# A change to a kernel

A Trainium2 kernel in raw Bass. Each change is traced through the code before it is run; then its result is given, and at the end why.

## The inputs

From the reference program:

~~~python
kernel_name = 'mk_decoder_postln_d1_seqx_r2_0c94f0'
~~~

The reference program's inputs, by name, type and shape:

~~~text
x: float32 [8, 1024, 512]
ctx_2048: float32 [8, 64, 1024]
mask_BxS2_if0: int32 [8, 64]
L0_attn_proj_mat: float32 [32, 128]
L0_attn_Wq: float32 [512, 512]
L0_attn_bq: float32 [512]
L0_attn_Wk: float32 [512, 512]
L0_attn_bk: float32 [512]
L0_attn_Wv: float32 [512, 512]
L0_attn_bv: float32 [512]
L0_attn_Wo: float32 [512, 512]
L0_attn_bo: float32 [512]
L0_xattn_W_in: float32 [512, 512]
L0_xattn_b_in: float32 [512]
L0_xattn_g_res: float32 [512]
L0_xattn_g_init: float32 [1024]
L0_ffn_weight: float32 [512, 512]
L0_ffn_bias: float32 [512]
~~~

## The kernel

This version passes the check below. Parts that the changes do not touch are left out, as marked.

~~~python
from contextlib import ExitStack
import numpy as np
import concourse.bass as bass
from concourse import mybir
from concourse.alu_op_type import AluOpType as ALU
F32 = mybir.dt.float32
F32R = mybir.dt.float32r
BF16 = mybir.dt.bfloat16
I32 = mybir.dt.int32
ACT = mybir.ActivationFunctionType
AX_X = mybir.AxisListType.X
P = 128
BATCH, SEQ, D = 8, 1024, 512
HEADS, DH, MAP = 16, 32, 128
PATCHES, DCTX = 64, 1024
KD = D // P
CHUNK = 512
TPC = CHUNK // P
CHUNKS = SEQ // CHUNK
HPG = P // DH
GROUPS = HEADS // HPG
UNIT = 1024
# ... lines 23 to 28 stand in the diff
RMS_EPS = 1e-5
ROUND = 12582912.0
TWO_PI = float(np.nextafter(np.float32(2 * np.pi), np.float32(0)))
HALF_PI = float(np.float32(np.pi / 2))
TURNS = 1.0 / (2 * np.pi * np.sqrt(DH))
BLOCK = 32
FP6_MAX = 7.5
SCALE_MIN = 1e-30
NBLK = D // BLOCK
FP6_ROUND = 1.5 * 2.0 ** 20
EXPONENT = 0x7F800000
MAGNITUDE = 0x7FFFFFFF
class Order:
    def __init__(self, steps, left):
# ... lines 43 to 57 stand in the diff
        assert self.n % depth == 0 and self.left % depth == 0
        return self.place(mode, step) % depth
def wait(eng, sem, value):
    if isinstance(value, int) and value <= 0:
        return
    eng.wait_ge(sem, value)
def attention_steps():
    K = lambda c, g: ("k", c, g)
    Q = lambda c, g: ("q", c, g)
    V = lambda c, t: ("v", c, t)
# ... lines 68 to 88 stand in the diff
    GEMM = ("k", "q", "v", "wo", "out", "kvt")
    order = Order([s for s in steps if s[0] in GEMM], left)
    hi_order = Order([s for s in steps if s[0] in ("k", "q", "out")], left)
    proj_of = lambda s: ("k" if s < KUNITS else "q", (s % KUNITS) // (2 * GROUPS), (s % (2 * GROUPS)) // 2)
    ctx = ExitStack()
    with ctx:
        sb = lambda name, shape, dt=F32: ctx.enter_context(nc.sbuf_tensor(name, shape, dt))
        ps = lambda name, shape: ctx.enter_context(nc.psum_tensor(name, shape, F32))
        sem = lambda name: ctx.enter_context(nc.semaphore(name))
# ... lines 98 to 101 left out
        bias = {"k": sb("bk_col", [P, GROUPS]), "q": sb("bq_col", [P, GROUPS])}
        bv_all = sb("bv_all", [P, D])
        bo_all = sb("bo_all", [P, D])
        ident = sb("ident", [P, P])
# ... lines 106 to 108 left out
        with ExitStack() as pre:
            stage = {m: pre.enter_context(nc.sbuf_tensor(f"w{m}_stage", [P, KD, D], F32)) for m in "kvqo"}
            pstage = pre.enter_context(nc.sbuf_tensor("proj_stage", [P, 2, MAP], F32))
            psem = lambda name: pre.enter_context(nc.semaphore(name))
# ... lines 113 to 117 left out
            def _(sp):
# ... lines 119 to 124 left out
            def _(act):
# ... lines 126 to 132 left out
            def _(dve):
# ... lines 134 to 149 left out
                dve.tensor_tensor(proj_lo[:], pstage[:], proj_hi[:].bitcast(F32), ALU.subtract).then_inc(lo_done, 1)
# ... lines 151 to 156 left out
        fold = sb("fold", [P, UNIT])
        feat = [sb(f"feat{r}", [P, 2, UNIT]) for r in range(3)]
        kv_rows = sb("kv_rows", [P, GROUPS, 2 * MAP])
        kv_cols = sb("kv_cols", [P, 2, D])
# ... lines 161 to 163 left out
        stats = sb("stats", [P, TPC, 6])
        moments = sb("moments", [P, TPC, 2])
# ... lines 166 to 168 left out
        kv_sum = ps("kv_sum", [P, GROUPS, 2 * MAP])
        bank = [ps(f"bank{r}", [P, D]) for r in range(2)]
        xt_loaded, x_loaded, stored = sem("xt_loaded"), sem("x_loaded"), sem("stored")
        split_hi, x_split = sem("split_hi"), sem("x_split")
        x_biased = sem("x_biased")
        product_done, bank_free, hi_ready = sem("product_done"), sem("bank_free"), sem("hi_ready")
        phase_ready, rounded, frac_ready, fold_ready = sem("phase_ready"), sem("rounded"), sem("frac_ready"), sem("fold_ready")
        feat_ready, feat_used = sem("feat_ready"), sem("feat_used")
        kv_saved = sem("kv_saved")
        summed, stats_done, moments_done = sem("summed"), sem("stats_done"), sem("moments_done")
        ln_step, ln_ready, normed_ready = sem("ln_step"), sem("ln_ready"), sem("normed_ready")
        xT_v = xT.rearrange("(k p) (c t) -> c p k t", p=P, t=CHUNK)
# ... lines 181 to 186 stand in the diff
        @block.sync
        def _(sp):
            def load_xt(k):
                wait(sp, x_split, k)
                sp.dma_start(xt_raw[:], xT_v[k]).then_inc(xt_loaded, 16)
            def load_x(k):
                wait(sp, stored, 16 * k)
# ... lines 194 to 216 left out
            batch(LAST, "tail")
        @block.gpsimd
        def _(pool):
            def split(i, c, mode):
# ... lines 221 to 227 stand in the diff
                pool.wait_ge(split_hi, k + 1)
                for n in range(KD):
                    last = pool.tensor_tensor(xt_lo[c][:, n, :], xt_raw[:, n, :], xt_hi[c][:, n, :].bitcast(F32), ALU.subtract)
                last.then_inc(x_split, 1)
# ... lines 232 to 237 left out
            def powers(k):
                var = moments[:, :, 1]
                shifted, rstd, vr, square, inv, scale = (ln[:, n, :] for n in range(6))
# ... lines 241 to 244 left out
                pool.wait_ge(moments_done, k + 1)
# ... lines 246 to 274 left out
        def _(pe):
# ... lines 276 to 280 left out
                return last
            def batch(i, mode):
                def freed(*places):
                    wait(pe, bank_free, i * order.n + max(places) + 1)
# ... lines 285 to 298 stand in the diff
                                lambda m: xt_hi[c][:, m, :], lambda m: xt_lo[c][:, m, :]).then_inc(product_done, 1)
                    elif kind == "v":
                        _, c, t = s
                        freed(n - 2)
                        rows = slice(t * P, t * P + P)
                        product(b[:], lambda m: xt_hi[c][:, m, rows], lambda m: xt_lo[c][:, m, rows],
# ... lines 305 to 313 stand in the diff
                            dst = phases[:, u % 2, a * HALF:(a + 1) * HALF]
                            if u < KUNITS:
                                tok = ((u % 2) * 2 + a // 2) * P
                                lhs = [st[:, a % 2, tok:tok + P]] * 2
# ... lines 318 to 322 left out
                            last = pe.matmul(dst, lhs[1], rhs[1], start=False, stop=True)
                        last.then_inc(phase_ready, 1)
                    elif kind == "kv":
# ... lines 326 to 332 stand in the diff
                        for t in range(2):
                            for h in range(HPG):
                                col = (HPG * g + h) * DH
                                last = pe.matmul(
                                    kv_sum[DH * h:DH * h + DH, g, :], v[c][:, 2 * pair + t, col:col + DH],
                                    f[:, :, t * D + h * MAP:t * D + h * MAP + MAP],
                                    start=(c == 0 and pair == 0 and t == 0 and g % 2 == 0),
# ... lines 340 to 357 stand in the diff
                                last = pe.matmul(b[DH * h:DH * h + DH, 0:HALF],
                                                 kv_cols[:, half, g * P + h * DH:g * P + h * DH + DH],
                                                 f[:, half, h * HALF:(h + 1) * HALF], start=(half == 0), stop=(half == 1))
# ... lines 361 to 367 stand in the diff
            batch(0, "first")
            with pe.Fori(1, LAST) as i:
                batch(i, "loop")
# ... lines 371 to 387 stand in the diff
            def batch(i, mode):
                for s in steps:
                    if not runs(mode, s):
# ... lines 391 to 413 stand in the diff
                        last.then_inc(hi_ready, 1)
                    elif kind == "out":
                        u = s[1]
                        b = bank[order.ring(mode, s, 2)]
                        c, g, half = (u - KUNITS) // (2 * GROUPS), (u // 2) % GROUPS, u % 2
                        act.wait_ge(product_done, order.at(i, mode, s) + 1)
                        act.activation(att_hi[:, g, half * HALF:(half + 1) * HALF], b[:, 0:HALF], ACT.Identity).then_inc(hi_ready, 1)
            batch(0, "first")
            with act.Fori(1, LAST) as i:
                batch(i, "loop")
            batch(LAST, "tail")
        @block.vector
        def _(dve):
            def batch(i, mode):
# ... lines 428 to 445 stand in the diff
                                          ALU.bitwise_and).then_inc(fold_ready, 1)
                    elif kind in ("k", "q"):
                        _, c, g = s
                        k = (0 if kind == "k" else CHUNKS * GROUPS) + c * GROUPS + g
                        st = stack[k % 2]
                        dve.wait_ge(hi_ready, hi_order.at(i, mode, s) + 1)
# ... lines 452 to 455 left out
                        last.then_inc(bank_free, 1)
                    elif kind == "v":
                        _, c, t = s
                        dve.wait_ge(product_done, n + 1)
                        if mode != "first":
# ... lines 461 to 471 stand in the diff
                        dve.wait_ge(hi_ready, hi_order.at(i, mode, s) + 1)
                        cols = slice(half * HALF, (half + 1) * HALF)
                        dve.tensor_tensor(att_lo[:, g, cols], b[:, 0:HALF], att_hi[:, g, cols].bitcast(F32),
# ... lines 475 to 487 stand in the diff
                        last.then_inc(stats_done, 1)
                        dve.wait_ge(stats_done, k + 1)
                        dve.tensor_scalar(counted[:], stats[:, 0, 0:1], 1.0, None, ALU.mult)
                        for t in range(TPC):
# ... lines 492 to 498 stand in the diff
                                                     ALU.subtract, ALU.mult)
                        last.then_inc(normed_ready, 1)
            batch(0, "first")
            with dve.Fori(1, LAST) as i:
                batch(i, "loop")
            batch(LAST, "tail")
PAIR = 2
TILES = range(PAIR)
PAIRS = BATCH * SEQ // (PAIR * P)
PPB = SEQ // (PAIR * P)
BODY_BATCHES = 2
BODY = BODY_BATCHES * PPB
BODIES = PAIRS // BODY
LIN, QUANT, BACK, FFN = 1, 2, 3, 4
RING = BODY
def slot_steps(s):
    new_batch = s % PPB == 0
    steps = [("select", s)] * new_batch
    steps += [("lin", s - LIN, t) for t in TILES]
    steps += [("turn", s, t) for t in TILES]
    steps += [("patch", s), ("count", s), ("choose", s), ("table", s)] * new_batch
    steps += [("scale", s - QUANT)]
# ... lines 521 to 527 stand in the diff
    GEMM = ("lin", "turn", "ffn", "back")
    every = [x for slot in slots for x in slot]
    left = {x for x in every if x[1] < 0}
    order = Order([x for x in every if x[0] in GEMM], left)
    hi_order = Order([x for x in every if x[0] in ("turn", "back")], left)
    ctx = ExitStack()
    with ctx:
        sb = lambda name, shape, dt=F32: ctx.enter_context(nc.sbuf_tensor(name, shape, dt))
        ps = lambda name, shape: ctx.enter_context(nc.psum_tensor(name, shape, F32))
        sem = lambda name: ctx.enter_context(nc.semaphore(name))
# ... lines 538 to 540 left out
        ident = sb("ident2", [P, P])
        decay_sb = sb("decay_sb", [PATCHES, P])
        places_sb = sb("places_sb", [PATCHES, SEQ])
        patch_of_row = sb("patch_of_row", [P, 1])
# ... lines 545 to 551 stand in the diff
        with ExitStack() as pre:
            pt = lambda name, shape, dt=F32: pre.enter_context(nc.sbuf_tensor(name, shape, dt))
            psem = lambda name: pre.enter_context(nc.semaphore(name))
# ... lines 555 to 562 left out
            own, wf_ready, lens_ready = psem("own_prep"), psem("wf_ready"), psem("lens_ready")
# ... lines 564 to 567 left out
            def _(sp):
# ... lines 569 to 572 left out
            def _(act):
# ... lines 574 to 578 left out
                for to, of in loads:
                    act.dma_start(to, of).then_inc(const_in, 16)
# ... lines 581 to 587 left out
            def _(dve):
                done = [0]
                def chain(instruction):
                    done[0] += 1
                    instruction.then_inc(own, 1)
# ... lines 593 to 599 stand in the diff
                wide = lambda a: a[:].unsqueeze(2).to_broadcast([P, KD * NBLK, BLOCK])
                chain(dve.tensor_reduce(wscale[:], blocks(wf_stage), AX_X, ALU.max, apply_absolute_value=True))
                chain(dve.tensor_scalar(wscale[:], wscale[:], 1.0 / FP6_MAX, SCALE_MIN, ALU.mult, ALU.max))
# ... lines 603 to 612 left out
                dve.tensor_tensor(blocks(wq), blocks(wq), wide(wscale), ALU.mult).then_inc(wf_ready, 1)
# ... lines 614 to 629 left out
            def _(pe):
# ... lines 631 to 638 left out
        xs = [sb(f"xs{r}", [P, PAIR, ROW]) for r in range(RING)]
        turn_hi = [sb(f"turn_hi{n}", [P, KD * P], F32R) for n in TILES]
        turn_lo = [sb(f"turn_lo{n}", [P, KD * P], F32R) for n in TILES]
        back_hi = [sb(f"back_hi{n}", [P, KD * P], F32R) for n in TILES]
        back_lo = [sb(f"back_lo{n}", [P, KD * P], F32R) for n in TILES]
        scaled = [sb(f"scaled{r}", [P, PAIR * D]) for r in range(2)]
        grid = sb("grid", [P, PAIR * D])
# ... lines 646 to 654 stand in the diff
        is_end = sb("is_end", [P, SEQ])
        ended = sb("ended", [P, SEQ])
        chosen = [sb(f"chosen{b}", [P, SEQ], F32R) for b in range(BODY_BATCHES)]
# ... lines 658 to 663 left out
        x_loaded = [sem(f"x2_loaded{r}") for r in range(RING)]
        stored = [sem(f"stored2_{r}") for r in range(RING)]
        context_in = sem("context_in")
        product_done, bank_free, hi_ready = sem("product2_done"), sem("bank2_free"), sem("hi2_ready")
        at_end_ready, summed, mean_square_ready, ctx_inv_ready = sem("at_end_ready"), sem("square_summed"), sem("mean_square_ready"), sem("ctx_inv_ready")
        patch_ready, counted, counts_read, ended_ready, clipped = sem("patch_ready"), sem("counted"), sem("counts_read"), sem("ended_ready"), sem("clipped")
# ... lines 670 to 676 stand in the diff
        def runs(mode, step):
            return step[1] < 0 if mode == "tail" else (mode == "loop" or step[1] >= 0)
        def place(mode, step):
            if step in order.full:
                return order.place(mode, step)
# ... lines 682 to 687 stand in the diff
            def body(i, mode):
                for s, _ in slots_of(mode):
                    if s % PPB == 0:
                        b = BODY_BATCHES * i + s // PPB
                        wait(sp, patch_ready, b)
                        sp.dma_start(context[:], ctx_in[b]).then_inc(context_in, 16)
                    if mode != "first":
                        sp.wait_ge(stored[s % RING], 16 * i)
                    sp.dma_start(xs[s % RING][:], normed_v[BODY * i + s]).then_inc(x_loaded[s % RING], 16)
# ... lines 697 to 700 left out
        def _(pool):
            wide = lambda a: a[:].unsqueeze(2).to_broadcast([P, PAIR * NBLK, BLOCK])
            blocks = lambda a: a[:].rearrange("p (b j) -> p b j", j=BLOCK)
            def body(i, mode):
                for s, steps in slots_of(mode):
                    for step in steps:
                        kind, k = step[0], step[1]
                        pair = BODY * i + k
# ... lines 709 to 711 left out
                        elif kind == "scale" and runs(mode, step):
                            pool.wait_ge(scale_ready, pair + 1)
                            if mode != "first" or k >= 2:
                                pool.wait_ge(product_done, i * order.n + place(mode, ("back", k - 2, PAIR - 1)) + 1)
                            for t in TILES:
                                rows = scaled[k % 2][:, t * D:(t + 1) * D].rearrange("p (b j) -> p b j", j=BLOCK)
                                of = xs[k % RING][:, t, 0:D].rearrange("p (b j) -> p b j", j=BLOCK)
                                by = inv[:, t * NBLK:(t + 1) * NBLK].unsqueeze(2).to_broadcast([P, NBLK, BLOCK])
# ... lines 720 to 728 stand in the diff
                                last = pool.tensor_tensor(xs[k % RING][:, t, 0:D], xs[k % RING][:, t, 0:D], bf_all[:], ALU.add)
                            last.then_inc(biased, 1)
            body(0, "first")
# ... lines 732 to 735 left out
        def _(pe):
# ... lines 737 to 743 left out
            def body(i, mode):
                def freed(*places):
                    wait(pe, bank_free, i * order.n + max(places) + 1)
                for step in (x for _, steps in slots_of(mode) for x in steps if runs(mode, x)):
# ... lines 748 to 754 left out
                    if kind == "turn":
                        pe.wait_ge(x_loaded[k % RING], 16 * (i + 1))
# ... lines 757 to 768 left out
                    elif kind == "count":
                        pe.wait_ge(at_end_ready, batch + 1)
                        wait(pe, counts_read, batch)
# ... lines 772 to 774 left out
                    elif kind == "table":
                        pe.wait_ge(patch_ready, batch + 1)
                        wait(pe, table_read, batch)
                        pe.matmul(table_sum[:], decay_sb[:], patch[:], start=True, stop=True).then_inc(table_done, 1)
                    elif kind == "back":
                        pe.wait_ge(d_ready, BODY * i + k + 1)
                        freed(last_use)
                        for m in range(KD):
                            at = t * D + m * P
                            last = pe.transpose(b[:, m * P:(m + 1) * P], scaled[k % 2][:, at:at + P], ident[:])
                        last.then_inc(product_done, 1)
                    elif kind == "ffn":
                        freed(last_use, place(mode, ("back", k, t)))
                        product(b[:], back_hi[t], back_lo[t], wf_hi, wf_lo, True).then_inc(product_done, 1)
# ... lines 789 to 793 left out
        def _(act):
            def store(i, k):
                pair = BODY * i + k
                act.wait_ge(normed3, PAIR * (pair + 1))
                act.dma_start(out_v[pair], xs[k % RING][:, :, 0:D]).then_inc(stored[k % RING], 16)
            def body(i, mode):
                for s, steps in slots_of(mode):
# ... lines 801 to 814 stand in the diff
                            continue
                        for t in TILES:
                            n = first + t
                            rows = xs[(s - lag) % RING][:, t, 0:D]
                            act.activation(rows, rows, ACT.Identity, scale=rstd[:, n:n + 1], bias=shift[:, n:n + 1]).then_inc(ready, 1)
# ... lines 820 to 827 left out
        def _(dve):
            def body(i, mode):
                for s, steps in slots_of(mode):
                    slot = BODY * i + s
                    for step in steps:
                        kind, k = step[0], step[1]
# ... lines 834 to 842 stand in the diff
                            b = bank[order.ring(mode, step, len(bank))]
                        if kind == "select":
                            dve.tensor_scalar(at_end[:], places_sb[:], ends[:, bass.ds(batch, 1)], None, ALU.is_equal).then_inc(at_end_ready, 1)
                            dve.wait_ge(context_in, 16 * (batch + 1))
                            dve.scalar_tensor_tensor(squares[:], context[:], 1.0, context[:], ALU.mult, ALU.mult,
                                                     accum_out=square_sum[:]).then_inc(summed, 1)
                            dve.wait_ge(summed, batch + 1)
                            dve.tensor_scalar(mean_square[:], square_sum[:], 1.0 / DCTX, RMS_EPS, ALU.mult, ALU.add).then_inc(mean_square_ready, 1)
                        elif kind == "lin":
# ... lines 852 to 858 stand in the diff
                            dve.tensor_tensor(lo[t][:], b[:], hi[t][:].bitcast(F32), ALU.subtract).then_inc(bank_free, 1)
                        elif kind == "patch":
                            dve.wait_ge(ctx_inv_ready, batch + 1)
                            dve.scalar_tensor_tensor(patch[:], context[:, 0:D], ctx_inv[:], g_init_all[:], ALU.mult, ALU.mult).then_inc(patch_ready, 1)
                        elif kind == "count":
# ... lines 864 to 866 left out
                            dve.tensor_tensor_scan(ended[:], is_end[:], is_end[:], 0.0, ALU.add, ALU.max).then_inc(ended_ready, 1)
                        elif kind == "choose":
                            dve.wait_ge(ended_ready, batch + 1)
                            dve.tensor_scalar(ended[:], ended[:], 1.0, 0.0, ALU.subtract, ALU.max).then_inc(clipped, 1)
                            dve.wait_ge(clipped, batch + 1)
                            dve.tensor_scalar(chosen[bb][:], ended[:], float(PATCHES - 1), patch_of_row[:, 0:1], ALU.min, ALU.is_equal).then_inc(chosen_ready, 1)
                        elif kind == "table":
                            dve.wait_ge(table_done, batch + 1)
                            dve.tensor_tensor(table[:], table_sum[:], b_in_all[:], ALU.add).then_inc(table_read, 1)
# ... lines 876 to 879 left out
                            dve.tensor_tensor(table_parts[bb][low, :], table[low, :], table_parts[bb][low, :].bitcast(F32), ALU.subtract).then_inc(table_ready, 1)
                        elif kind == "scale":
                            dve.wait_ge(normed2, PAIR * (pair + 1))
                            wait(dve, d_ready, pair)
                            dve.tensor_reduce(scale[:], xs[k % RING][:, :, 0:D].rearrange("p l (b j) -> p l b j", j=BLOCK), AX_X, ALU.max,
                                              apply_absolute_value=True).then_inc(peak_ready, 1)
                            dve.wait_ge(peak_ready, pair + 1)
                            dve.tensor_scalar(scale[:], scale[:], 1.0 / FP6_MAX, SCALE_MIN, ALU.mult, ALU.max).then_inc(scale_known, 1)
                            dve.wait_ge(scale_known, pair + 1)
                            dve.reciprocal(inv[:], scale[:]).then_inc(scale_ready, 1)
# ... lines 890 to 920 stand in the diff
                            dve.tensor_scalar(grid[:].bitcast(I32), y[:].bitcast(I32), EXPONENT, None, ALU.bitwise_and).then_inc(exponent_ready, 1)
                            dve.wait_ge(exponent_ready, pair + 1)
# ... lines 923 to 935 stand in the diff
            body(BODIES, "tail")
def _layout(inputs):
    a = {k: np.asarray(v) for k, v in inputs.items()}
# ... lines 939 to 942 left out
    back = np.arange(PATCHES)[None, :] - np.arange(PATCHES)[:, None]
# ... lines 944 to 969 left out
~~~

## The check

Each version is built for the chip and then run in the instruction-level simulator with its race detector on. The run must end, and the outputs must be finite and agree with the reference within bounds. A version can fail by a data race, a semaphore race, a deadlock, NaN or inf, wrong values, a read of memory that it has not written, or a refusal by the build. The simulator fills memory that was never written with NaN and refuses most reads of bytes that still belong to an earlier tile.

## Change 1, to the kernel above

~~~diff
--- before.py
+++ after.py
@@ -23,6 +23,7 @@
 HALF = UNIT // HPG
 KUNITS = CHUNKS * GROUPS * 2
 UNITS = 2 * KUNITS
+START = 24
 ROW = D + 1
 RMS_COL = D
 LN_EPS = 1e-5
@@ -43,15 +44,18 @@
         self.full = {s: n for n, s in enumerate(steps)}
         self.first = {s: n for n, s in enumerate(s for s in steps if s not in left)}
         self.tail = {s: n for n, s in enumerate(s for s in steps if s in left)}
-        self.n, self.left = len(steps), len(self.tail)
+        self.n, self.left, self.left_over = len(steps), len(self.tail), left
     def place(self, mode, step, back=0):
         if back:
+            assert self.first[step] == self.full[step] - self.left
             return self.full[step] - self.left - self.n
         if mode == "first":
             return self.first[step]
         if mode == "tail":
             return self.tail[step] - self.left
         return self.full[step] - self.left
+    def of(self, mode, step, by):
+        return self.place(mode, step, back=by in self.left_over and step not in self.left_over)
     def at(self, i, mode, step, back=0):
         return i * self.n + self.place(mode, step, back)
     def ring(self, mode, step, depth):
@@ -68,21 +72,27 @@
     W = lambda c, t: ("wo", c, t)
     kv = lambda u: ("kv", u)
     out = lambda u: ("out", u)
+    fold = lambda u: ("fold", u)
     after = {
-        0: [K(0, 1), V(0, 2)], 1: [V(0, 3)], 2: [K(0, 2), kv(0)], 3: [kv(1), W(1, 0)],
-        4: [K(0, 3), kv(2)], 5: [kv(3), W(1, 1)], 6: [K(1, 0), kv(4)], 7: [kv(5), V(1, 0), V(1, 1)],
-        8: [K(1, 1), kv(6), V(1, 2)], 9: [kv(7), V(1, 3)], 10: [K(1, 2), kv(8)],
-        11: [kv(9), W(1, 2)], 12: [K(1, 3), kv(10)], 13: [kv(11), W(1, 3), ("stats", 1)], 14: [Q(0, 0), kv(12)], 15: [kv(13)],
-        16: [Q(0, 1), kv(14), ("norm", 1)], 17: [kv(15), ("kvsave",)], 18: [Q(0, 2), ("kvt", 0), ("kvt", 1), out(16)],
-        19: [out(17)], 20: [Q(0, 3), out(18)], 21: [out(19)], 22: [Q(1, 0), out(20)], 23: [out(21)],
-        24: [Q(1, 1), out(22)], 25: [out(23)], 26: [Q(1, 2), W(0, 0), W(0, 1)],
-        27: [W(0, 2), W(0, 3), out(24)], 28: [Q(1, 3), out(25), out(26), ("stats", 0)],
-        29: [out(27)], 30: [out(28), ("norm", 0)], 31: [out(29)],
+        24: [out(22), fold(24)], 25: [out(23), fold(25), V(0, 0)], 26: [Q(1, 2), fold(26), W(0, 0), W(0, 1)],
+        27: [W(0, 2), fold(27), W(0, 3), out(24)], 28: [Q(1, 3), out(25), fold(28), out(26), ("stats", 0)],
+        29: [out(27), fold(29), V(0, 1)], 30: [K(0, 0), out(28), fold(30), ("norm", 0)],
+        31: [out(29), fold(31), V(0, 2), ("last_features",), out(30), V(0, 3)],
+        0: [K(0, 1), out(31), fold(0)], 1: [fold(1)], 2: [K(0, 2), kv(0), fold(2)], 3: [kv(1), fold(3), W(1, 0)],
+        4: [K(0, 3), kv(2), fold(4)], 5: [kv(3), fold(5), W(1, 1)], 6: [K(1, 0), kv(4), fold(6)],
+        7: [kv(5), V(1, 0), fold(7), V(1, 1)], 8: [K(1, 1), kv(6), fold(8), V(1, 2)], 9: [kv(7), fold(9), V(1, 3)],
+        10: [K(1, 2), kv(8), fold(10)], 11: [kv(9), fold(11), W(1, 2)], 12: [K(1, 3), kv(10), fold(12)],
+        13: [kv(11), ("kvsave", 0), fold(13)], 14: [Q(0, 0), kv(12), fold(14)], 15: [kv(13), W(1, 3), fold(15), ("kvt", 0)],
+        16: [Q(0, 1), kv(14), fold(16)], 17: [kv(15), ("kvsave", 1), fold(17), ("stats", 1)],
+        18: [Q(0, 2), out(16), fold(18)], 19: [out(17), ("kvt", 1), fold(19), ("norm", 1)], 20: [Q(0, 3), out(18), fold(20)],
+        21: [out(19), fold(21)], 22: [Q(1, 0), out(20), fold(22)], 23: [Q(1, 1), out(21), fold(23)],
     }
-    steps = [("last_features",), K(0, 0), out(30), V(0, 0), out(31), V(0, 1)]
-    for s in range(UNITS):
-        steps += [("phase", s)] + after[s] + [("fold", s)]
-    left = {("last_features",), out(30), out(31), ("stats", 1), ("norm", 1)} | {W(1, t) for t in range(TPC)}
+    steps = []
+    for u in [*range(START, UNITS), *range(START)]:
+        steps += [("phase", u)] + after[u]
+    own = {K(0, 0)} | {V(0, t) for t in range(TPC)}
+    ahead = steps[:steps.index(("phase", 0))]
+    left = {x for x in ahead if x not in own} | {out(31), ("stats", 1), ("norm", 1)} | {W(1, t) for t in range(TPC)}
     return steps, left
 def attention(nc, x, xT, WqT, bq, WkT, bk, WvT, bv, WoT, bo, proj, eye, normed):
     steps, left = attention_steps()
@@ -181,6 +191,9 @@
         x_v = x.rearrange("(c l p) d -> c p l d", p=P, l=TPC)
         normed_v = normed.rearrange("(c l p) d -> c p l d", p=P, l=TPC)
         LAST = BATCH
+        first_uses = [next(s for s in steps if s[0] in ("k", "v") and s[1] == c) for c in range(CHUNKS)]
+        def batch_of(i, step):
+            return i - 1 if step in left else i
         def runs(mode, step):
             return (step in left) if mode == "tail" else (mode == "loop" or step not in left)
         block = ctx.enter_context(nc.Block())
@@ -221,7 +234,8 @@
                 k = 2 * i + c
                 pool.wait_ge(xt_loaded, 16 * (k + 1))
                 if mode != "first":
-                    pool.wait_ge(product_done, order.at(i, mode, ("q", c, GROUPS - 1), back=1) + 1)
+                    last_query = ("q", c, GROUPS - 1)
+                    pool.wait_ge(product_done, order.at(i, mode, last_query, back=last_query not in left) + 1)
                 for n in range(KD):
                     last = pool.tensor_tensor(xt_hi[c][:, n, :], xt_raw[:, n, :], zero[:].to_broadcast([P, CHUNK]), ALU.add)
                 last.then_inc(split_hi, 1)
@@ -285,14 +299,14 @@
                 for s in steps:
                     if not runs(mode, s):
                         continue
-                    kind = s[0]
+                    kind, own = s[0], batch_of(i, s)
                     if kind in GEMM:
                         n = order.place(mode, s)
                         b = bank[order.ring(mode, s, 2)]
+                    if s in first_uses:
+                        pe.wait_ge(x_split, 2 * own + s[1] + 1)
                     if kind in ("k", "q"):
                         _, c, g = s
-                        if kind == "k" and g == 0:
-                            pe.wait_ge(x_split, 2 * i + c + 1)
                         freed(n - 2)
                         cols = slice(g * P, g * P + P)
                         product(b[:], lambda m: whi[kind][:, m, cols], lambda m: wlo[kind][:, m, cols],
@@ -305,9 +319,8 @@
                                 lambda m: whi["v"][:, m, :], lambda m: wlo["v"][:, m, :]).then_inc(product_done, 1)
                     elif kind == "phase":
                         u = s[1]
-                        U = UNITS * i + u
-                        source = proj_of(u)
-                        freed(order.place(mode, source))
+                        U = UNITS * own + u
+                        freed(order.of(mode, proj_of(u), s))
                         wait(pe, frac_ready, U - 1)
                         st = stack[(u // 2) % 2]
                         for a in range(4):
@@ -326,7 +339,7 @@
                         u = s[1]
                         c, g, pair = u // (2 * GROUPS), (u // 2) % GROUPS, u % 2
                         if u == 0:
-                            wait(pe, kv_saved, i)
+                            wait(pe, kv_saved, 2 * i)
                         pe.wait_ge(feat_ready, UNITS * i + u + 1)
                         freed(order.place(mode, ("v", c, 2 * pair + 1)))
                         f = feat[u % 3]
@@ -340,18 +353,18 @@
                                     stop=(c == CHUNKS - 1 and pair == 1 and t == 1), skip_group_check=True)
                         last.then_inc(feat_used, 1)
                     elif kind == "kvt":
-                        half = s[1]
-                        pe.wait_ge(kv_saved, i + 1)
+                        pe.wait_ge(kv_saved, 2 * i + s[1] + 1)
                         freed(n - 2)
-                        for g in range(GROUPS):
-                            last = pe.transpose(b[:, g * P:(g + 1) * P], kv_rows[:, g, half * MAP:half * MAP + MAP], ident[:])
+                        for half in range(2):
+                            for g in range(2):
+                                to = (2 * half + g) * P
+                                last = pe.transpose(b[:, to:to + P], kv_rows[:, 2 * s[1] + g, half * MAP:half * MAP + MAP], ident[:])
                         last.then_inc(product_done, 1)
                     elif kind == "out":
                         u = s[1]
-                        own = i - 1 if s in left else i
                         g = (u // 2) % GROUPS
                         pe.wait_ge(feat_ready, UNITS * own + u + 1)
-                        freed(n - 2, order.place(mode, ("kvt", 1), back=s in left))
+                        freed(n - 2, order.of(mode, ("kvt", g // 2), s))
                         f = feat[u % 3]
                         for half in range(2):
                             for h in range(HPG):
@@ -361,7 +374,7 @@
                         last.then_inc(product_done, 1)
                     elif kind == "wo":
                         _, c, t = s
-                        freed(n - 2, order.place(mode, ("out", KUNITS + 8 * c + 7)))
+                        freed(n - 2, order.of(mode, ("out", KUNITS + 8 * c + 7), s))
                         rows = slice(t * P, t * P + P)
                         product(b[:], lambda m: att_hi[:, m, rows], lambda m: att_lo[:, m, rows],
                                 lambda m: whi["o"][:, m, :], lambda m: wlo["o"][:, m, :]).then_inc(product_done, 1)
@@ -371,17 +384,19 @@
             batch(LAST, "tail")
         @block.scalar
         def _(act):
-            def features(i, mode, u):
-                U = UNITS * i + u
+            def features(i, mode, u, by):
+                own = batch_of(i, by)
+                U = UNITS * own + u
                 f = feat[u % 3]
                 act.wait_ge(frac_ready, U + 1)
-                before = {0: 30 - UNITS, 1: 31 - UNITS, 2: 29 - UNITS}.get(u, u - 3)
-                if mode != "first" or before >= 0:
-                    if before % UNITS < KUNITS:
-                        act.wait_ge(feat_used, KUNITS * i + before + 1)
-                    else:
-                        last_body = before < 0 and ("out", before % UNITS) not in left
-                        act.wait_ge(product_done, order.at(i, mode, ("out", before % UNITS), back=last_body) + 1)
+                before = {0: 30, 1: 31, 2: 29}.get(u, u - 3)
+                if 3 <= u < KUNITS + 3:
+                    act.wait_ge(feat_used, KUNITS * own + before + 1)
+                elif u >= 3:
+                    act.wait_ge(product_done, i * order.n + order.of(mode, ("out", before), by) + 1)
+                elif mode != "first":
+                    last_body = ("out", before) not in left
+                    act.wait_ge(product_done, order.at(i, mode, ("out", before), back=last_body) + 1)
                 act.activation(f[:, 1, :], frac[u % 2][:], ACT.Sin, scale=-TWO_PI)
                 act.wait_ge(fold_ready, U + 1)
                 act.activation(f[:, 0, :], fold[:], ACT.Sin, scale=-TWO_PI, bias=HALF_PI).then_inc(feat_ready, 1)
@@ -391,23 +406,23 @@
                         continue
                     kind = s[0]
                     if kind == "last_features":
-                        features(i - 1, "loop", UNITS - 1)
+                        features(i, mode, UNITS - 1, s)
                     elif kind == "phase":
                         u = s[1]
-                        U = UNITS * i + u
+                        U = UNITS * batch_of(i, s) + u
                         act.wait_ge(phase_ready, U + 1)
                         wait(act, feat_ready, U - 1)
                         wait(act, fold_ready, U - 1)
                         act.activation(frac[u % 2][:], phases[:, u % 2, :], ACT.Identity, bias=ROUND).then_inc(rounded, 1)
                         if u >= 1:
-                            features(i, mode, u - 1)
+                            features(i, mode, u - 1, s)
                     elif kind in ("k", "q"):
                         _, c, g = s
                         b = bank[order.ring(mode, s, 2)]
                         k = (0 if kind == "k" else CHUNKS * GROUPS) + c * GROUPS + g
                         st = stack[k % 2]
                         act.wait_ge(product_done, order.at(i, mode, s) + 1)
-                        wait(act, phase_ready, UNITS * i + 2 * k - 2)
+                        wait(act, phase_ready, UNITS * batch_of(i, s) + 2 * k - 2)
                         for lo in (0, 1):
                             part = slice(64 * lo, 64 * lo + 64)
                             last = act.activation(st[part, lo, :], b[part, :], ACT.Identity, bias=bias[kind][part, g:g + 1])
@@ -428,18 +443,18 @@
                 for s in steps:
                     if not runs(mode, s):
                         continue
-                    kind = s[0]
+                    kind, own = s[0], batch_of(i, s)
                     if kind in GEMM:
                         n = order.at(i, mode, s)
                         b = bank[order.ring(mode, s, 2)]
                     if kind == "phase":
                         u = s[1]
-                        dve.wait_ge(rounded, UNITS * i + u + 1)
+                        dve.wait_ge(rounded, UNITS * own + u + 1)
                         dve.scalar_tensor_tensor(frac[u % 2][:], frac[u % 2][:], ROUND, phases[:, u % 2, :],
                                                  ALU.subtract, ALU.subtract).then_inc(frac_ready, 1)
                     elif kind == "fold":
                         u = s[1]
-                        U = UNITS * i + u
+                        U = UNITS * own + u
                         dve.wait_ge(frac_ready, U + 1)
                         wait(dve, feat_ready, U)
                         dve.tensor_scalar(fold[:].bitcast(I32), frac[u % 2][:].bitcast(I32), MAGNITUDE, None,
@@ -461,11 +476,13 @@
                             dve.wait_ge(feat_used, KUNITS * (i - 1) + 8 * c + 8)
                         dve.tensor_tensor(v[c][:, t, :], b[:], bv_all[:], ALU.add).then_inc(bank_free, 1)
                     elif kind == "kvsave":
-                        dve.wait_ge(feat_used, KUNITS * i + KUNITS)
-                        dve.tensor_scalar(kv_rows[:], kv_sum[:], 1.0 / MAP, None, ALU.mult).then_inc(kv_saved, 1)
+                        pair = slice(2 * s[1], 2 * s[1] + 2)
+                        dve.wait_ge(feat_used, KUNITS * i + 12 + 4 * s[1])
+                        dve.tensor_scalar(kv_rows[:, pair, :], kv_sum[:, pair, :], 1.0 / MAP, None, ALU.mult).then_inc(kv_saved, 1)
                     elif kind == "kvt":
                         dve.wait_ge(product_done, n + 1)
-                        dve.tensor_copy(kv_cols[:, s[1], :], b[:]).then_inc(bank_free, 1)
+                        dve.tensor_copy(kv_cols[:, :, 2 * s[1] * P:2 * (s[1] + 1) * P],
+                                        b[:].rearrange("p (f n) -> p f n", f=2)).then_inc(bank_free, 1)
                     elif kind == "out":
                         u = s[1]
                         g, half = (u // 2) % GROUPS, u % 2
@@ -475,13 +492,13 @@
                                           ALU.subtract).then_inc(bank_free, 1)
                     elif kind == "wo":
                         _, c, t = s
-                        k = 2 * i + c if s not in left else 2 * i - 1
+                        k = 2 * own + c
                         dve.wait_ge(product_done, n + 1)
                         dve.wait_ge(x_biased, k + 1)
                         last = dve.tensor_tensor(res[:, t, 0:D], b[:], res[:, t, 0:D], ALU.add)
                         last.then_inc(bank_free, 1)
                     elif kind == "stats":
-                        k = 2 * i if s not in left else 2 * i - 1
+                        k = 2 * own + s[1]
                         dve.wait_ge(bank_free, order.at(i, mode, ("wo", s[1], TPC - 1)) + 1)
                         for t in range(TPC):
                             last = dve.bn_stats(stats[:, t, :], res[:, t, 0:D])
@@ -492,7 +509,7 @@
                             last = dve.bn_aggr(moments[:, t, :], stats[:, t, :])
                         last.then_inc(moments_done, 1)
                     elif kind == "norm":
-                        k = 2 * i if s not in left else 2 * i - 1
+                        k = 2 * own + s[1]
                         dve.wait_ge(ln_ready, k + 1)
                         for t in range(TPC):
                             last = dve.tensor_scalar(res[:, t, 0:D], res[:, t, 0:D], moments[:, t, 0:1], ln[:, 5, t:t + 1],
@@ -521,7 +538,7 @@
     steps += [("ffn", s - FFN, t) for t in TILES]
     steps += [("norms", s)]
     steps += [("back", s - BACK, t) for t in TILES]
-    steps += [("quant", s - QUANT), ("shift", s)]
+    steps += [("quant", s - QUANT)]
     return steps
 def context_and_quantised(nc, normed, ctx_in, lens, WinT, b_in, g_res, g_init, Wf, bf, eye, triangle, decay, places, out):
     slots = [slot_steps(s) for s in range(BODY)]
@@ -545,7 +562,9 @@
         ends = sb("ends", [PATCHES, BATCH])
         ones = sb("ones", [PATCHES, P], BF16)
         minus_half = sb("minus_half", [P, 2 * PAIR])
-        moments = sb("moments2", [P, 2 * PAIR, 2])
+        eps4 = sb("eps4", [P, 2 * PAIR])
+        sums = [sb(f"sums{r}", [P, 2 * PAIR]) for r in range(2)]
+        var = sb("var", [P, 2 * PAIR])
         bank = [ps(f"bank2_{r}", [P, D]) for r in range(4)]
         counts = ps("counts", [P, SEQ])
         table_sum = ps("table_sum", [P, D])
@@ -593,7 +612,9 @@
                     dve.wait_ge(own, done[0])
                 dve.memset(ones[:], 1.0)
                 dve.memset(minus_half[:], -0.5)
-                dve.memset(moments[:], 1.0)
+                dve.memset(eps4[:], LN_EPS)
+                for a in (*sums, var):
+                    dve.memset(a[:], 1.0)
                 dve.wait_ge(wf_in, 16)
                 flat = lambda a: a[:].rearrange("p k i -> p (k i)")
                 blocks = lambda a: flat(a).rearrange("p (b j) -> p b j", j=BLOCK)
@@ -646,9 +667,10 @@
         quantised = sb("quantised", [P, PAIR * D])
         scale = sb("scale", [P, PAIR * NBLK])
         inv = sb("inv", [P, PAIR * NBLK])
-        stats = sb("stats2", [P, 2 * PAIR, 6])
+        neg_mean = sb("neg_mean", [P, 2 * PAIR])
+        neg_part = sb("neg_part", [P, 2 * PAIR])
+        centred = [sb(f"centred{n}", [P, D]) for n in range(2 * PAIR)]
         shifted = sb("shifted", [P, 2 * PAIR])
-        ready_stats = sb("ready_stats", [P, 1])
         rstd = sb("rstd", [P, 2 * PAIR])
         shift = sb("shift", [P, 2 * PAIR])
         at_end = sb("at_end", [PATCHES, SEQ], BF16)
@@ -670,7 +692,7 @@
         chosen_ready, table_done, table_read, table_hi, table_ready = sem("chosen_ready"), sem("table_done"), sem("table_read"), sem("table_hi"), sem("table_ready")
         peak_ready, scale_known, scale_ready, y_ready = sem("peak_ready"), sem("scale_known"), sem("scale_ready"), sem("y_ready")
         exponent_ready, grid_ready, rounded, q_ready, d_ready = sem("exponent_ready"), sem("grid_ready"), sem("rounded2"), sem("q_ready"), sem("d_ready")
-        biased, stats_done, moments_done, shifted_ready = sem("biased2"), sem("stats2_done"), sem("moments2_done"), sem("shifted_ready")
+        biased, means_ready, var_ready, shifted_ready = sem("biased2"), sem("means_ready"), sem("var_ready"), sem("shifted_ready")
         rstd_ready, shift_ready, normed2, normed3 = sem("rstd_ready"), sem("shift_ready"), sem("normed2"), sem("normed3")
         normed_v = normed.rearrange("(n l p) d -> n p l d", p=P, l=PAIR)
         out_v = out.rearrange("b (n l p) d -> (b n) p l d", p=P, l=PAIR)
@@ -682,6 +704,13 @@
             return order.place(mode, (step[0], step[1] + BODY, *step[2:]), back=1)
         def slots_of(mode):
             return enumerate(slots[:FFN] if mode == "tail" else slots)
+        def norms_of(mode, s):
+            return [(lag, first) for what, lag, first in (("lin", LIN, 0), ("ffn", FFN, PAIR)) if runs(mode, (what, s - lag))]
+        STATS = {
+            "first": lambda i, s: PAIR * (max(0, s + 1 - LIN) + max(0, s + 1 - FFN)),
+            "loop": lambda i, s: i * (2 * PAIR * BODY) + PAIR * ((s + 1 - LIN) + (s + 1 - FFN)),
+            "tail": lambda i, s: i * (2 * PAIR * BODY) + PAIR * (s + 1 - FFN),
+        }
         block = ctx.enter_context(nc.Block())
         @block.sync
         def _(sp):
@@ -720,9 +749,16 @@
                                 last = pool.tensor_tensor(rows, of, by, ALU.mult)
                             last.then_inc(y_ready, 1)
                         elif kind == "norms":
-                            pool.wait_ge(shifted_ready, BODY * i + s + 1)
+                            slot = BODY * i + s
+                            wait(pool, var_ready, STATS[mode](i, s))
+                            pool.tensor_tensor(shifted[:], var[:], eps4[:], ALU.add).then_inc(shifted_ready, 1)
+                            pool.wait_ge(shifted_ready, slot + 1)
                             pool.tensor_tensor(rstd[:], shifted[:], minus_half[:], ALU.pow).then_inc(rstd_ready, 1)
+                            pool.wait_ge(rstd_ready, slot + 1)
+                            pool.tensor_tensor(shift[:], neg_mean[:], rstd[:], ALU.mult).then_inc(shift_ready, 1)
                         elif kind == "quant" and runs(mode, step):
+                            pool.wait_ge(rounded, pair + 1)
+                            pool.tensor_tensor(quantised[:], quantised[:], grid[:], ALU.subtract).then_inc(q_ready, 1)
                             pool.wait_ge(q_ready, pair + 1)
                             pool.tensor_tensor(blocks(scaled[k % 2]), blocks(quantised), wide(scale), ALU.mult).then_inc(d_ready, 1)
                             for t in TILES:
@@ -801,14 +837,18 @@
                     if mode != "first" or s > FFN:
                         store(i, s - FFN - 1)
                     for step in steps:
-                        if not runs(mode, step):
-                            continue
                         kind, k = step[0], step[1]
-                        if kind in ("turn", "back"):
+                        if kind in ("turn", "back") and runs(mode, step):
                             t = step[2]
                             act.wait_ge(product_done, order.at(i, mode, step) + 1)
                             to = (turn_hi if kind == "turn" else back_hi)[t]
                             act.activation(to[:], bank[order.ring(mode, step, len(bank))][:], ACT.Identity).then_inc(hi_ready, 1)
+                        elif kind == "norms":
+                            act.wait_ge(means_ready, 2 * (BODY * i + s + 1))
+                            for lag, first in norms_of(mode, s):
+                                for n in range(first, first + PAIR):
+                                    act.activation(centred[n][:], xs[(s - lag) % RING][:, n - first, 0:D], ACT.Square, scale=D ** -0.5,
+                                                   bias=neg_part[:, n:n + 1], accum_out=var[:, n:n + 1]).then_inc(var_ready, 1)
                     act.wait_ge(shift_ready, BODY * i + s + 1)
                     for kind, lag, ready, first in (("lin", LIN, normed2, 0), ("ffn", FFN, normed3, PAIR)):
                         if not runs(mode, (kind, s - lag)):
@@ -834,9 +874,7 @@
                         pair = BODY * i + k
                         batch = BODY_BATCHES * i + k // PPB
                         bb = (k // PPB) % BODY_BATCHES
-                        if kind in ("norms", "shift"):
-                            pass
-                        elif not runs(mode, step):
+                        if kind != "norms" and not runs(mode, step):
                             continue
                         if kind in GEMM:
                             n, t = order.at(i, mode, step), step[2]
@@ -852,7 +890,7 @@
                             rows = xs[k % RING]
                             dve.wait_ge(product_done, n + 1)
                             dve.scalar_tensor_tensor(rows[:, t, 0:D], rows[:, t, 0:D], rows[:, t, RMS_COL:RMS_COL + 1], b[:],
-                                                     ALU.mult, ALU.add).then_inc(bank_free, 1)
+                                                     ALU.mult, ALU.add, accum_out=sums[s % 2][:, t:t + 1]).then_inc(bank_free, 1)
                         elif kind in ("turn", "back"):
                             hi, lo = (turn_hi, turn_lo) if kind == "turn" else (back_hi, back_lo)
                             dve.wait_ge(hi_ready, hi_order.at(i, mode, step) + 1)
@@ -890,31 +928,15 @@
                         elif kind == "ffn":
                             dve.wait_ge(product_done, n + 1)
                             dve.wait_ge(biased, pair + 1)
-                            dve.tensor_tensor(xs[k % RING][:, t, 0:D], b[:], xs[k % RING][:, t, 0:D], ALU.add).then_inc(bank_free, 1)
+                            rows = xs[k % RING][:, t, 0:D]
+                            dve.scalar_tensor_tensor(rows, b[:], 1.0, rows, ALU.mult, ALU.add,
+                                                     accum_out=sums[s % 2][:, PAIR + t:PAIR + t + 1]).then_inc(bank_free, 1)
                         elif kind == "norms":
-                            have = [(what, lag, first) for what, lag, first in (("lin", LIN, 0), ("ffn", FFN, PAIR))
-                                    if runs(mode, (what, s - lag))]
-                            for what, lag, _ in have[-1:]:
-                                dve.wait_ge(bank_free, order.at(i, mode, (what, s - lag, PAIR - 1)) + 1)
-                            for what, lag, first in have:
-                                for t in TILES:
-                                    dve.bn_stats(stats[:, first + t, :], xs[(s - lag) % RING][:, t, 0:D]).then_inc(stats_done, 1)
-                            done = STATS[mode](i, s)
-                            wait(dve, stats_done, done)
-                            if have:
-                                dve.tensor_scalar(ready_stats[:], stats[:, have[0][2], 0:1], 1.0, None, ALU.mult)
-                            for what, lag, first in have:
-                                for t in TILES:
-                                    dve.bn_aggr(moments[:, first + t, :], stats[:, first + t, :]).then_inc(moments_done, 1)
-                            wait(dve, moments_done, done)
-                            if mode == "loop" or mode == "tail" or s - FFN >= 1:
-                                dve.wait_ge(normed3, PAIR * (slot - FFN))
-                            if mode != "tail" and (mode == "loop" or s >= 2):
-                                dve.wait_ge(normed2, PAIR * (slot - LIN))
-                            dve.tensor_scalar(shifted[:], moments[:, :, 1], LN_EPS, None, ALU.add).then_inc(shifted_ready, 1)
-                        elif kind == "shift":
-                            dve.wait_ge(rstd_ready, slot + 1)
-                            dve.scalar_tensor_tensor(shift[:], moments[:, :, 0], -1.0, rstd[:], ALU.mult, ALU.mult).then_inc(shift_ready, 1)
+                            for lag, _ in norms_of(mode, s)[-1:]:
+                                dve.wait_ge(bank_free, order.at(i, mode, ({LIN: "lin", FFN: "ffn"}[lag], s - lag, PAIR - 1)) + 1)
+                            wait(dve, shift_ready, slot)
+                            dve.tensor_scalar(neg_part[:], sums[s % 2][:], -D ** -1.5, None, ALU.mult).then_inc(means_ready, 1)
+                            dve.tensor_scalar(neg_mean[:], sums[s % 2][:], -1.0 / D, None, ALU.mult).then_inc(means_ready, 1)
                         elif kind == "quant":
                             y = scaled[k % 2]
                             dve.wait_ge(y_ready, pair + 1)
@@ -923,13 +945,6 @@
                             dve.tensor_scalar(grid[:], grid[:], 1.0, FP6_ROUND, ALU.max, ALU.mult).then_inc(grid_ready, 1)
                             dve.wait_ge(grid_ready, pair + 1)
                             dve.tensor_tensor(quantised[:], y[:], grid[:], ALU.add).then_inc(rounded, 1)
-                            dve.wait_ge(rounded, pair + 1)
-                            dve.tensor_tensor(quantised[:], quantised[:], grid[:], ALU.subtract).then_inc(q_ready, 1)
-            STATS = {
-                "first": lambda i, s: PAIR * (max(0, s + 1 - LIN) + max(0, s + 1 - FFN)),
-                "loop": lambda i, s: i * (2 * PAIR * BODY) + PAIR * ((s + 1 - LIN) + (s + 1 - FFN)),
-                "tail": lambda i, s: i * (2 * PAIR * BODY) + PAIR * (s + 1 - FFN),
-            }
             body(0, "first")
             with dve.Fori(1, BODIES) as i:
                 body(i, "loop")
~~~

### Trace

1. Hunks in order.
- `START = 24`, `Order.left_over`, `Order.of` and an assert in `place`: alter the counts waited for on `product_done` and `bank_free`.
- `attention_steps`: the steps start at phase 24, the folds have their own positions, and `left` becomes larger.
- `first_uses`, `batch_of`; the `x_split` wait moves; `split` changes its `back`.
- PE and scalar: phase, `kv`, `kvt` and `out` waits; `features` gains `by`.
- Vector: `kvsave` in two halves, so `kv_saved` rises twice per batch; `kv_rows`, `kv_cols`, `kv_sum` by group pair; indices of stats and norm.
- Second kernel: `moments`, `stats` and `ready_stats` go. `eps4`, `sums`, `var`, `neg_mean`, `neg_part` and `centred` come, with `means_ready` and `var_ready`. Shift and the second rounding subtraction move to Pool, the squares to ScalarE.

2. `place(..., back=1)` with a non-left step. Does the assert `self.first[step] == self.full[step] - self.left` hold? It needs every left GEMM step ahead of it. The last left GEMM step is W(1,3) in phase 15. Phase 24 asks for Q(1,0), placed in 22; phase 26 asks for Q(1,1), in 23; left outs ask for kvt 0 (after W(1,3) in 15) or kvt 1 (19). All lie behind W(1,3), so the assert holds. The value i*n + full - left - n is the previous iteration's place, which also serves tail mode at i = 8.

3. Stack ring. K(0,0) in phase 30 has k = 0 and waits `phase_ready` at 32*i - 2, which means unit 29 of the earlier batch is done. `stack[0]` was last held by Q(1,2), k = 14, units 28 and 29. Q(1,2) is left, so it waits for 32*(i-1)+26, covering units 24 and 25 of k = 12. Both are closed by `wait(act, phase_ready, UNITS * batch_of(i, s) + 2 * k - 2)`.

4. Features ring of three. Called at phase 24, u = 23 has `by` left and own = i-1; it needs out(20), not left, so `order.of` steps back. u = 26 needs out(23), left, with no step back. u = 0, 1, 2 need outs 30, 31, 29, all left, placed at full - left. u = 3..18 use `feat_used` 16*own + u - 2, and before runs from 0 to 15. The counts agree. At phase 31, fold(31) waits for `feat_ready` U, given by features(30) called from phase 31; that in turn needs fold(30), placed in 30. No cycle.

5. `kvsave`. Pair 0 waits for `feat_used` 16i+12, so kv(11) is done, and groups 0 and 1 close with units 8..11. A group is 256 fp32 = 1 KiB, so pair 0 is one bank and pair 1 the other. PE's kv(12) writes the other bank than the one VectorE reads, so there is no collision as the Trainium skill's PSUM page defines it by bank and quadrant. The next kv(0) waits for `kv_saved` 2*i. Next, `kvt` writes tile (2*half+g) of the bank, and the copy with `"p (f n) -> p f n"` puts half f at columns 256*s. That matches `kv_cols[:, half, g * P + ...]`. Out(16..19) need pair 0 only; out(20) is placed in 22, after kvt 1 in 19.

6. x split. V(0,0) is the first of c = 0 in the new order and K(1,0) of c = 1, so `first_uses` catches both. V(0,0) now stands in phase 25, ahead of W(0,*) and stats(0) of the earlier batch. PE thus waits there for the next batch's `x_split`. If Pool calls `powers(2i)` before `split(i+1, 0)`, it waits for `moments_done` of a stats step that PE cannot feed, which would be a cycle. Pool's order stands in left-out lines 246 to 274, so this remains open and does not carry the verdict.

7. Second kernel, arithmetic. `neg_part` = -sum·D^-1.5, and Square of x·D^-0.5 + `neg_part` summed over D gives the variance. `neg_mean`·rstd is the shift. Counts: after the first body `var_ready` is 2*(7+4) = 22. Loop i = 1, s = 0 waits for 16*2 + 2*(0-3) = 26, and four activations were added. In tail mode slot 0 runs lin(-1) and ffn(-4): +4; slot 1 runs ffn only: +2. The formula's steps agree.

8. Reuse of `var` and `neg_part`. ScalarE's slot s+1 waits for `means_ready` 2*(slot+2), which VectorE gives after `wait(dve, shift_ready, slot)`, after Pool's read of `var`. `neg_part` is rewritten after Pool's shift, which followed `var_ready`, hence after the squares. `centred` is separated by the same chain. Closed for slots that have squares.

9. Quant on Pool. Its q subtraction reads `grid` and `quantised`; VectorE rewrites `grid` after `dve.wait_ge(y_ready, pair + 1)` for the next pair, and Pool issues that scale after waiting for `q_ready`. Closed.

10. Who writes `neg_mean` before its first read? Only VectorE: `dve.tensor_scalar(neg_mean[:], sums[s % 2][:], -1.0 / D, ...).then_inc(means_ready, 1)`. The memset list gains `(*sums, var)` plus `eps4`; `neg_mean` is absent. Pool reads it in `pool.tensor_tensor(shift[:], neg_mean[:], rstd[:], ALU.mult)`. Pool never waits for `means_ready`; it leans on `var_ready`, which ScalarE raises after waiting for the means.

11. Does that hold in slot 0 of first mode? `norms_of("first", 0)` tests lin(-1) and ffn(-4): neither runs, so the list is empty and ScalarE raises nothing. `STATS["first"](0, 0)` = 2*(max(0,0)+max(0,-3)) = 0, and `wait` returns for value <= 0. Pool's remaining waits are `shifted_ready` 1 and `rstd_ready` 1, both its own.

12. Could another chain order them? The other way, VectorE's `wait(dve, shift_ready, slot)` has slot = 0 and is skipped as well. VectorE's patch waits for `ctx_inv_ready`, evidently raised at the select step, ahead of Pool's norms. Scale, back and ffn do not run in slot 0. ScalarE waits for `means_ready` 2, but Pool does not wait on ScalarE here. So Pool's read and VectorE's first write of `neg_mean` are unordered both ways. The Trainium skill's overview page says the engines run in parallel and synchronise only through semaphores.

13. What kind of failure? VectorE has turn, patch, count, choose and table ahead of its norms, so Pool likely reads first and finds old or unwritten bytes. The slot-0 shift is used by no activation, so outputs need not be NaN. The earlier kernel and the setup block held SBUF before, so whether those bytes are NaN cannot be formed from the print. The missing order exists on every schedule.

14. Weighing: the printed counts of the attention part close, apart from Pool's unseen order, which could deadlock earlier. The certain fault is the unordered pair on `neg_mean` in slot 0. The forecast is a data race, with an unwritten read as the other face of the same fault.

Verdict before the run: it fails with a data race (chance of passing: 8 in 100).

### Result

The version read memory that it had not written, or went out of bounds.

~~~text
RuntimeError: Attempt to read data for sbuf tensor neg_mean (id: 105) accessed memory that's potentially conflicting with
  - xt_lo1 (line 105, 
~~~

## Trying a fix

Steps 10 to 12 found this fault: `neg_mean` (id 105) is read by Pool in slot 0 before VectorE writes it. The message is cut, but the other name, `xt_lo1` (its line 105), is an attention tile, so the bytes are still the first kernel's.

~~~diff
--- before.py
+++ after.py
@@ -756,4 +756,5 @@
                             pool.tensor_tensor(rstd[:], shifted[:], minus_half[:], ALU.pow).then_inc(rstd_ready, 1)
                             pool.wait_ge(rstd_ready, slot + 1)
+                            pool.wait_ge(means_ready, 2 * (slot + 1))
                             pool.tensor_tensor(shift[:], neg_mean[:], rstd[:], ALU.mult).then_inc(shift_ready, 1)
                         elif kind == "quant" and runs(mode, step):
~~~

VectorE raises `means_ready` twice per slot, so 2 * (slot + 1) orders Pool's read after the write. The next increments wait for `shift_ready`, raised after this wait. In slot 0 VectorE reaches its norms without Pool's shift, and `sums` holds ones, so no cycle or NaN is expected. Every later slot already has this order through `var_ready`. Left-out Pool lines and rounding in the new variance remain risks, but weigh little. Chance of passing: 86 in 100.

The patched version passed the check.

The run confirms that the wait removes the early read and adds no deadlock, and that the attention part passes unchanged; it was not run on a chip. The patch cures the fault. It holds Pool's slot-0 shift back until VectorE's `norms`. The same wait could stand before Pool's `shifted` instruction. A fill of `neg_mean` ahead of the body would end the unwritten read but still need an order against VectorE's first write.

## Why change 1 failed

The deciding rule is the check's: most reads of unwritten bytes or of bytes that still belong to an earlier tile are refused. Before the change `moments` was filled with 1.0 in the setup, and VectorE both wrote it and read it for `shift`, so slot 0 needed no order between engines over its bytes.

By the code a chip's output would not suffer. No normalising activation runs in slot 0, and slot 1 rewrites all of `shift`. This was not run on a chip.

The trace in hindsight. Steps 10 to 12 reached the cause. Step 14 chose the wrong face of it. Step 13 says "whether those bytes are NaN cannot be formed from the print", but that was not the question: the check refuses most reads of unwritten bytes and of an earlier tile's bytes alike. With no memset of `neg_mean`, and VectorE's turn, count, choose and table steps ahead of its `norms`, the read was likely to come before the first write. Step 14 then ranked the missing order above the premature read.

Step 12's remark that `ctx_inv_ready` is "evidently" raised at select rests on an unprinted line. It bears only on the claim of a race: had that wait ordered VectorE's write after Pool's read, the read would still have come before the first write.

Step 6's possible deadlock did not occur: the patched version has the same attention code and passed.

Step 9 closes `grid` but leaves out `quantised`, which Pool reads once more for `d_ready`. VectorE's `wait(dve, d_ready, pair)` closes that. The recounted 22, 26, +4 and +2 in step 7 hold.

To carry over. When an operand's producer and its reader end up on different engines and the wait between them is indirect, evaluate that wait in the first slot, where it may be 0. If nothing filled the buffer beforehand and the writer has a long queue ahead, forecast a read of unwritten or stale bytes before a race.
